# A change to a kernel

A Trainium2 kernel in Tile for eight cores. Each change is traced through the code before it is run; then its result is given, and at the end why.

## The inputs

From the reference program:

~~~python
kernel_name = 'mk_adj_preln_d2_adj_r2_608ef7'
_drawn_inputs = setup_float32
def setup_float32(seed: int=0):
    np.random.seed(seed)
    _w = jnp.asarray
    def _rec_inputs():
        import jax
        import jax.numpy as jnp
        _gk = jax.random.key(0)
        x = -0.0002928 + 1 * jax.random.normal(jax.random.fold_in(_gk, 1), (4096, 256), jnp.float32)
        _a = jax.random.bernoulli(jax.random.fold_in(_gk, 2), 0.000976562, (4096, 4096))
        _a = jnp.logical_or(_a, jnp.swapaxes(_a, -1, -2))
        _a = jnp.logical_or(_a, jnp.eye(4096, dtype=bool))
        _af = _a.astype(jnp.float32)
        adj = _af
        return (x, adj)
    x, adj = _rec_inputs()
    def _L0_gnn_setup():
        import jax, jax.numpy as jnp
        import numpy as np
        N = 4096
        D = 256
        L = 2
        NEG_SLOPE = 0.01
        def _gat_layer(x, W, adj):
            proj = x @ W
            Wh, Ws = jnp.split(proj, 2, axis=-1)
            scores = Wh @ Ws.T
            a = jax.nn.softmax(scores, axis=-1) * adj
            out = a @ Wh
            out = out + x
            return jax.nn.leaky_relu(out, NEG_SLOPE)
        key = jax.random.key(0)
        k1, k2, k3 = jax.random.split(key, 3)
        inputs = jax.random.normal(k1, (N, D), dtype=jnp.float32)
        adj = jax.random.randint(k2, (N, N), 0, 2).astype(jnp.float32)
        W_stack = jax.random.normal(k3, (L, D, 2 * D), dtype=jnp.float32) * (1.0 / np.sqrt(D))
        return {'inputs': inputs, 'adj': adj, 'W_stack': W_stack}
    _L0_gnn_all = _L0_gnn_setup()
    _L0_gnn_in = {k: v for k, v in _L0_gnn_all.items() if k in ('W_stack',)}
    del _L0_gnn_all
    def _L1_gnn_setup():
        import jax, jax.numpy as jnp
        import numpy as np
        N = 4096
        IN_C = 256
        OUT_C = 256
        key = jax.random.key(0)
        k1, k2, k3 = jax.random.split(key, 3)
        adj_matrix = jax.random.uniform(k1, (N, N), dtype=jnp.float32)
        x = jax.random.uniform(k2, (N, IN_C), dtype=jnp.float32)
        weight = jax.random.uniform(k3, (IN_C, OUT_C), dtype=jnp.float32) / 4 - 0.125
        return {'x': x, 'adj_matrix': adj_matrix, 'weight': weight}
    _L1_gnn_all = _L1_gnn_setup()
    _L1_gnn_in = {k: v for k, v in _L1_gnn_all.items() if k in ('weight',)}
    del _L1_gnn_all
    return {'x': x, 'adj': adj, 'L0_gnn_W_stack': _L0_gnn_in['W_stack'], 'L1_gnn_weight': _L1_gnn_in['weight']}
def setup_float32(seed=0):
    import zlib
    import numpy as np
    out = dict(_drawn_inputs(seed))
    spreads = {}
    factors = {'L0_gnn_W_stack': 3.848}
    for name, (base, spread) in spreads.items():
        noise = np.random.default_rng([zlib.crc32(name.encode()), seed]).standard_normal(out[name].shape)
        drawn = base * np.exp(spread * noise) if base else spread * noise
        out[name] = jnp.asarray(drawn.astype(out[name].dtype))
    for name, factor in factors.items():
        out[name] = (out[name] * factor).astype(out[name].dtype)
    return out
def setup_inputs():
    return {k: jnp.asarray(v).astype(jnp.bfloat16) for k, v in setup_float32(0).items()}
~~~

## The kernel

This version passes the check below.

~~~python
from contextlib import ExitStack
import concourse.bass as bass
import concourse.tile as tile
from concourse import mybir
BF = mybir.dt.bfloat16
HF = mybir.dt.float16
F32 = mybir.dt.float32
AF = mybir.ActivationFunctionType
ALU = mybir.AluOpType
AX = mybir.AxisListType
ET = mybir.EngineType
N, D, R, T = 4096, 256, 8, 4
P = 128
EPS = 1e-5
SLOPE = 0.01
def input_shard_spec():
    rows = (("core_a", "core_b", "hbm"), None)
    return {"x": rows, "adj": rows}
def kernel(tc, ins, outs):
    nc = tc.nc
    out = outs[0]
    with ExitStack() as es_:
        pool = lambda name, bufs: es_.enter_context(tc.sbuf_pool(name=name, bufs=bufs))
        pspool = lambda name, bufs: es_.enter_context(tc.psum_pool(name=name, bufs=bufs))
        const, keep, work, ework = pool("const", 1), pool("keep", 1), pool("work", 2), pool("ework", 3)
        adjp, small, snd_p, hTp = pool("adjp", 4), pool("small", 3), pool("snd_p", 4), pool("hTp", 4)
        ps_s, ps_t, ps_o = pspool("ps_s", 4), pspool("ps_t", 2), pspool("ps_o", 2)
        kv = [[keep.tile([P, R, 512], HF, name=f"kv{l}_{c}") for c in range(T)] for l in range(2)]
        gg = [keep.tile([P, R, D], HF, name=f"gg{c}") for c in range(T)]
        og = [kv[0][c][:, 0:4, :].rearrange("p a (b f) -> p (a b) f", b=2).bitcast(BF) for c in range(T)]
        cc = es_.enter_context(tc.collective(
            replica_groups=[list(range(R))], shared_outs=[a[:] for a in (*kv[0], *kv[1], *gg)], sems=16,
        ))
        es_.enter_context(tc.manual_schedule(engines={ET.PE, ET.DVE, ET.Activation, ET.Pool, ET.SP}))
        nc.scalar.preload_act_table_set("natural_log_exp_and_others")
        x0 = keep.tile([P, T, D], BF, name="x0")
        nc.sync.dma_start(out=x0[:], in_=ins["x"].rearrange("(t p) d -> p t d", p=P))
        wst = [const.tile([P, 2, 512], BF, name=f"wst{l}") for l in range(2)]
        wv = ins["L0_gnn_W_stack"].rearrange("l (k p) e -> l p k e", p=P)
        nc.sync.dma_start(out=wst[0][:], in_=wv[0])
        adj = [None] * T
        def load_adj(t, q=None, h=None):
            q = q or nc.gpsimd
            if h != 1:
                adj[t] = adjp.tile([P, N], BF, name="adj")
            src = ins["adj"][t * P:(t + 1) * P, :]
            if h is None:
                q.dma_start(out=adj[t][:], in_=src)
                return
            cut = lambda a: a.rearrange("p (r h f) -> p r h f", r=R, h=2)[:, :, h, :]
            q.dma_start(out=cut(adj[t][:]), in_=cut(src))
        load_adj(0, nc.sync)
        load_adj(1, nc.sync, 0)
        zw = const.tile([P, 512], BF, name="zw")
        nc.vector.memset(zw[:], 0.0)
        ident = const.tile([P, P], BF, name="ident")
        nc.gpsimd.memset(ident[:], 0.0)
        nc.gpsimd.affine_select(
            out=ident[:], in_=ident[:], compare_op=ALU.not_equal, fill=1.0, base=0,
            pattern=[[-1, P]], channel_multiplier=1,
        )
        identh = const.tile([P, P], HF, name="identh")
        nc.vector.tensor_copy(identh[:], ident[:])
        eps_t = const.tile([P, 1], F32, name="eps_t")
        nc.vector.memset(eps_t[:], EPS)
        warm = ps_o.tile([P, 512], F32, name="o")
        def keep_warm(k):
            for _ in range(k):
                nc.tensor.matmul(warm[:], zw[:, 0:P], zw[:], start=True, stop=True)
        keep_warm(9)
        at = [[keep.tile([P, R, P], BF, name=f"at{t}_{c}") for c in range(T)] for t in range(T)]
        resid = [[keep.tile([P, D], HF, name=f"res{t}") for t in range(T)]] * 2
        xr = [keep.tile([P, D], F32, name=f"xr{t}") for t in range(T)]
        qt = [[keep.tile([P, 2, P], HF, name=f"qt{t}") for t in range(T)]] * 2
        yown = [keep.tile([P, D], HF, name=f"yown{t}") for t in range(T)]
        dinv = keep.tile([P, T], F32, name="dinv")
        ldinv = keep.tile([P, T], F32, name="ldinv")
        deg = keep.tile([P, T], F32, name="deg")
        degh = keep.tile([P, T, 4], F32, name="degh")
        nc.vector.memset(degh[:], 0.0)
        def bcast(dst, src, sem):
            dst = dst if isinstance(dst, bass.AP) else dst[:]
            inc = cc.remote_dma_broadcast_einops(dst, src[:], remote_sem=cc.sems[sem], repeat="R p f -> S p R f")
            cc.wait_inc(cc.sems[sem], inc, acquire=[dst])
        def proj_a(l, t, early=False):
            tp = ps_s.tile([P, 2, P], HF, name="s") if early else ps_t.tile([P, 2, P], HF, name="tp")
            for k in range(2):
                nc.tensor.transpose(tp[:, k, :], resid[l][t][:, k * P:(k + 1) * P], identh[:])
            hT = hTp.tile([P, 2, P], HF, name="hT")
            nc.vector.tensor_copy(hT[:], tp[:])
            return hT
        def proj_b(l, t, hT, early=False):
            pj = ps_s.tile([P, 512], F32, name="s") if early else ps_t.tile([P, 512], F32, name="tp")
            for k in range(2):
                nc.tensor.matmul(pj[:, 0:D], hT[:, k, :], wst[l][:, k, 0:D], start=k == 0, stop=k == 1)
            for m in range(2):
                for k in range(2):
                    nc.tensor.matmul(
                        pj[:, D + m * P:D + (m + 1) * P], wst[l][:, k, D + m * P:D + (m + 1) * P], hT[:, k, :],
                        start=k == 0, stop=k == 1,
                    )
            snd = snd_p.tile([P, 512], HF, name="snd")
            nc.scalar.activation(out=snd[:], in_=pj[:], func=AF.Copy)
            bcast(kv[l][t], snd, l * T + t)
            return snd
        def proj_c(l, t, snd):
            tq = ps_t.tile([P, 2, P], HF, name="tp")
            for k in range(2):
                nc.tensor.transpose(tq[:, k, :], snd[:, k * P:(k + 1) * P], identh[:])
            nc.vector.tensor_copy(qt[l][t][:], tq[:])
        def adj_tr(t, c, dve=False):
            tp = ps_t.tile([P, R, P], BF, name="tp")
            for r in range(R):
                o = r * 512 + c * P
                nc.tensor.transpose(tp[:, r, :], adj[t][:, o:o + P], ident[:])
            if dve:
                nc.vector.tensor_copy(at[t][c][:], tp[:])
            else:
                nc.scalar.activation(out=at[t][c][:], in_=tp[:], func=AF.Copy)
        mv = small.tile([P, T, 2], F32, name="mv0")
        lv = small.tile([P, T], F32, name="lv0")
        sc = small.tile([P, T], F32, name="sc0")
        cent = [work.tile([P, D], F32, name="f32p" if t % 2 else "f32w") for t in range(T)]
        def ln_bn(t):
            bst = small.tile([P, 6], F32, name="ln_st")
            nc.vector.bn_stats(out=bst[:], in_=x0[:, t, :])
            nc.vector.bn_aggr(out=mv[:, t, :], in_=bst[:])
        def ln_rstd(a, b):
            nc.scalar.activation(out=lv[:, a:b], in_=mv[:, a:b, 1], func=AF.Ln, bias=eps_t[:])
            nc.scalar.activation(out=sc[:, a:b], in_=lv[:, a:b], func=AF.Exp, scale=-0.5)
        def ln_cent(t):
            nc.vector.tensor_scalar(
                out=cent[t][:], in0=x0[:, t, :], scalar1=mv[:, t, 0:1], scalar2=0.0, op0=ALU.subtract, op1=ALU.max
            )
        def ln_mul(t):
            nc.vector.tensor_scalar(out=resid[0][t][:], in0=cent[t][:], scalar1=sc[:, t:t + 1], scalar2=None, op0=ALU.mult)
        ln_bn(0)
        ln_rstd(0, 1)
        ln_cent(0)
        ln_bn(1)
        ln_mul(0)
        hT0 = proj_a(0, 0, True)
        ln_bn(2)
        ln_bn(3)
        ln_rstd(1, T)
        snds = [proj_b(0, 0, hT0, True)]
        keep_warm(7)
        for t in range(1, T):
            ln_cent(t)
        for t in range(1, T):
            ln_mul(t)
        hTs = [proj_a(0, t, True) for t in range(1, T)]
        proj_c(0, 0, snds[0])
        for t in range(1, T):
            snds.append(proj_b(0, t, hTs[t - 1], True))
            if t > 1:
                proj_c(0, t - 1, snds[t - 1])
        load_adj(1, h=1)
        load_adj(2)
        nc.gpsimd.dma_start(out=wst[1][:], in_=wv[1])
        wg = const.tile([P, 2, D], BF, name="wg")
        nc.gpsimd.dma_start(out=wg[:], in_=ins["L1_gnn_weight"].rearrange("(k p) e -> p k e", p=P))
        load_adj(3)
        adj_tr(0, 0)
        da = [keep.tile([P, D], F32, name=f"da{t}") for t in (1, 2)]
        djunk = const.tile([P, 1024], BF, name="djunk")
        djunk2 = const.tile([P, 1024], BF, name="djunk2")
        def degree_dve(t, h):
            nc.vector.tensor_scalar(
                out=djunk[:], in0=adj[t][:, h * 1024:(h + 1) * 1024], scalar1=1.0, scalar2=0.0,
                op0=ALU.mult, op1=ALU.add, accum_out=degh[:, t, h:h + 1],
            )
        def degree_act(t, h):
            nc.scalar.activation(
                out=djunk2[:], in_=adj[t][:, h * 1024:(h + 1) * 1024], func=AF.Copy, accum_out=degh[:, t, h:h + 1]
            )
        def degree_pool(t, b):
            a = da[t - 1]
            nc.gpsimd.tensor_tensor(
                out=a[:], in0=adj[t][:, 0:D] if b == 1 else a[:], in1=adj[t][:, b * D:(b + 1) * D], op=ALU.add
            )
        st = {}
        def s_stage(l, t, c):
            s = [ps_s.tile([P, 512], F32, name="s") for _ in range(2)]
            if (l, t) not in st:
                st[l, t] = dict(nm=small.tile([P, T], F32, name="nm"), ls=small.tile([P, 2 * T], F32, name="ls"), obs=[], n=0)
            d = st[l, t]
            i = d["n"]
            d["n"] += 1
            nm = d["nm"]
            hm = small.tile([P, 2], F32, name="hm")
            for h in range(2):
                for k in range(2):
                    nc.tensor.matmul(
                        s[h][:], qt[l][t][:, k, :],
                        kv[l][c][:, h * 4:(h + 1) * 4, D + k * P:D + (k + 1) * P], start=k == 0, stop=k == 1,
                    )
                nc.vector.reduce_max(hm[:, h:h + 1], s[h][:], axis=AX.X, negate=True)
            nc.vector.tensor_tensor(out=nm[:, i:i + 1], in0=hm[:, 0:1], in1=hm[:, 1:2], op=ALU.min)
            e = [ework.tile([P, 512], HF, name=f"e{h}") for h in range(2)]
            for h in range(2):
                nc.scalar.activation(
                    out=e[h][:], in_=s[h][:], func=AF.Exp, bias=nm[:, i:i + 1], accum_out=d["ls"][:, h * T + i:h * T + i + 1]
                )
            return e
        def t_stage(l, t, c, e):
            tp = ps_t.tile([P, R, P], HF, name="tp")
            for r in range(R):
                nc.tensor.transpose(tp[:, r, :], e[r // 4][:, (r % 4) * P:(r % 4 + 1) * P], identh[:])
            pt = ework.tile([P, R, P], HF, name="pt")
            nc.vector.tensor_tensor(out=pt[:], in0=tp[:], in1=at[t][c][:], op=ALU.mult)
            return pt
        def o_stage(l, t, c, pt):
            o = ps_o.tile([P, D], F32, name="o")
            for r in range(R):
                nc.tensor.matmul(o[:], pt[:, r, :], kv[l][c][:, r, 0:D], start=r == 0, stop=r == R - 1)
            obs = st[l, t]["obs"]
            if len(obs) < T - 1 or t < 2:
                ob = work.tile([P, D], F32, name=f"ob{len(obs)}")
                nc.scalar.activation(out=ob[:], in_=o[:], func=AF.Copy)
                obs.append(ob)
                return None
            return o
        def weights_a(l, t):
            d = st[l, t]
            d["nmin"] = small.tile([P, 1], F32, name="nmin")
            nc.vector.tensor_reduce(out=d["nmin"][:], in_=d["nm"][:], axis=AX.X, op=ALU.min)
            d["w"] = small.tile([P, 2, T], F32, name="w")
            for h in range(2):
                nc.scalar.activation(out=d["w"][:, h, :], in_=d["nm"][:], func=AF.Exp, scale=-1.0, bias=d["nmin"][:])
        def weights_b(l, t):
            d = st[l, t]
            junk = small.tile([P, 2 * T], F32, name="junk")
            lt = small.tile([P, 1], F32, name="lt")
            nc.vector.scalar_tensor_tensor(
                out=junk[:], in0=d["w"][:].rearrange("p h c -> p (h c)"), scalar=1.0, in1=d["ls"][:],
                op0=ALU.mult, op1=ALU.mult, accum_out=lt[:],
            )
            rl = small.tile([P, 1], F32, name="rl")
            nc.vector.reciprocal(rl[:], lt[:])
            wl = small.tile([P, T], F32, name="wl")
            nc.vector.tensor_scalar(out=wl[:], in0=d["w"][:, 0, :], scalar1=rl[:], scalar2=None, op0=ALU.mult)
            d["wl"] = wl
            d["acc"] = resid[l][t]
        def partial(l, t, i):
            d = st[l, t]
            na = hTp.tile([P, D], F32, name="acc")
            if t >= 2 and i == T - 2:
                nc.vector.scalar_tensor_tensor(
                    out=na[:], in0=d["obs"][i][:], scalar=d["wl"][:, i:i + 1], in1=d["acc"][:], op0=ALU.mult, op1=ALU.add
                )
            else:
                ob = d["obs"][i]
                nc.gpsimd.tensor_scalar(
                    out=ob[:], in0=ob[:], scalar1=d["wl"][:, i:i + 1], scalar2=0.0, op0=ALU.mult, op1=ALU.add
                )
                nc.gpsimd.tensor_tensor(out=na[:], in0=ob[:], in1=d["acc"][:], op=ALU.add)
            d["acc"] = na
        def finish(l, t, o):
            d = st[l, t]
            if o is None:
                pre = d["acc"]
            else:
                pre = work.tile([P, D], F32, name="f32p")
                nc.vector.scalar_tensor_tensor(
                    out=pre[:], in0=o[:], scalar=d["wl"][:, T - 1:T], in1=d["acc"][:], op0=ALU.mult, op1=ALU.add
                )
            if l == 0:
                nc.vector.scalar_tensor_tensor(out=resid[1][t][:], in0=pre[:], scalar=SLOPE, in1=pre[:], op0=ALU.mult, op1=ALU.max)
                return
            xo = work.tile([P, D], F32, name="f32w")
            if t >= 2:
                nc.vector.scalar_tensor_tensor(out=xo[:], in0=pre[:], scalar=SLOPE, in1=pre[:], op0=ALU.mult, op1=ALU.max)
                nc.vector.tensor_tensor(out=xr[t][:], in0=xo[:], in1=x0[:, t, :], op=ALU.add)
            else:
                nc.scalar.activation(out=xo[:], in_=pre[:], func=AF.Relu, scale=1.0 - SLOPE)
                nc.gpsimd.tensor_scalar(out=pre[:], in0=pre[:], scalar1=SLOPE, scalar2=0.0, op0=ALU.mult, op1=ALU.add)
                nc.gpsimd.tensor_tensor(out=pre[:], in0=pre[:], in1=x0[:, t, :], op=ALU.add)
                nc.gpsimd.tensor_tensor(out=xr[t][:], in0=xo[:], in1=pre[:], op=ALU.add)
        def finish_f(t):
            d = st[1, t]
            bst = small.tile([P, 6], F32, name="ln_st")
            nc.vector.bn_stats(out=bst[:], in_=xr[t][:])
            mv = small.tile([P, 2], F32, name="g_mv")
            nc.vector.bn_aggr(out=mv[:], in_=bst[:])
            lv = small.tile([P, 1], F32, name="g_lv")
            nc.scalar.activation(out=lv[:], in_=mv[:, 1:2], func=AF.Ln, bias=eps_t[:])
            sc = small.tile([P, 1], F32, name="g_sc")
            nc.scalar.activation(out=sc[:], in_=lv[:], func=AF.Exp, scale=-0.5, bias=ldinv[:, t:t + 1])
            d["g"] = (mv, sc)
        def finish_g(t):
            mv, sc = st[1, t]["g"]
            nb = small.tile([P, 1], F32, name="g_nb")
            nc.vector.scalar_tensor_tensor(out=nb[:], in0=mv[:, 0:1], scalar=-1.0, in1=sc[:], op0=ALU.mult, op1=ALU.mult)
            g = work.tile([P, D], HF, name="g")
            nc.scalar.activation(out=g[:], in_=xr[t][:], func=AF.Relu, scale=sc[:], bias=nb[:])
            return g
        def y_a(t, g):
            tp = ps_t.tile([P, 2, P], HF, name="tp")
            for k in range(2):
                nc.tensor.transpose(tp[:, k, :], g[:, k * P:(k + 1) * P], identh[:])
            gT = hTp.tile([P, 2, P], HF, name="hT")
            nc.vector.tensor_copy(gT[:], tp[:])
            return gT
        def y_b(t, gT):
            py = ps_t.tile([P, D], F32, name="tp")
            for k in range(2):
                nc.tensor.matmul(py[:], gT[:, k, :], wg[:, k, :], start=k == 0, stop=k == 1)
            nc.scalar.activation(out=yown[t][:], in_=py[:], func=AF.Copy)
            bcast(gg[t], yown[t], 8 + t)
        order = ((0, 0), (1, 0), (0, 1), (1, 1), (0, 2), (1, 2), (0, 3), (2, 0), (1, 3), (2, 1), (2, 2), (2, 3))
        items = [(l, *a) for l in range(2) for a in (*order, *((3, c) for c in range(T)))]
        last_of = {(l, t): max(n for n, i in enumerate(items) if i[:2] == (l, t)) for l in range(2) for t in range(T)}
        zt = [None] * T
        def z_own(t):
            zt[t] = ps_s.tile([P, D], F32, name="s")
            nc.tensor.matmul(zt[t][:], identh[:], yown[t][:], start=True, stop=False)
        def z_part(t, c):
            for r in range(R):
                nc.tensor.matmul(
                    zt[t][:], at[t][c][:, r, :], gg[c][:, r, :], start=False, stop=c == T - 1 and r == R - 1
                )
        def z_fin(t):
            rl = work.tile([P, D], F32, name="f32w")
            nc.scalar.activation(out=rl[:], in_=zt[t][:], func=AF.Relu, scale=dinv[:, t:t + 1])
            fo = work.tile([P, D], BF, name="fo")
            nc.vector.tensor_tensor(out=fo[:], in0=rl[:], in1=xr[t][:], op=ALU.add)
            bcast(og[t], fo, 12 + t)
            nc.sync.dma_start(out=out.rearrange("(r t p) d -> t p r d", r=R, t=T)[t], in_=og[t])
        dq = [(t, h) for t in range(1, T) for h in range(4)]
        aq = [(t, c) for t in range(2, T) for c in range(T)]
        NI = len(items)
        es, pts = {}, {}
        es[0] = s_stage(*items[0])
        proj_c(0, 3, snds[3])
        adj_tr(1, 0, True)
        es[1] = s_stage(*items[1])
        adj_tr(0, 1, True)
        adj_tr(1, 1, True)
        dq = [(t, b) for t in (1, 2) for b in range(1, N // D)]
        def t_step(n):
            pts[n] = t_stage(*items[n], es.pop(n))
        stages = []
        def run_stages():
            ready = list(stages)
            stages.clear()
            for kind, t_, arg in ready:
                if kind[0] == "w":
                    stages.append((kind[1:], t_, arg))
                elif kind == "l":
                    l_, t_ = t_
                    finish(l_, t_, None)
                    stages.append((("wa", "wwf")[l_], t_, None))
                elif kind == "a":
                    stages.append(("b", t_, proj_a(1, t_)))
                elif kind == "b":
                    stages.append(("c", t_, proj_b(1, t_, arg)))
                elif kind == "c":
                    proj_c(1, t_, arg)
                elif kind == "f":
                    stages.append(("g", t_, finish_f(t_)))
                elif kind == "g":
                    stages.append(("wya", t_, finish_g(t_)))
                elif kind == "ya":
                    stages.append(("yb", t_, y_a(t_, arg)))
                else:
                    y_b(t_, arg)
        ends = {last_of[k]: k for k in last_of}
        for n in range(NI + 1):
            lt_prev, lt_cur, lt_next = ends.get(n - 1), ends.get(n), ends.get(n + 1)
            run_stages()
            if lt_next:
                weights_a(*lt_next)
            if lt_cur:
                weights_b(*lt_cur)
                partial(*lt_cur, 0)
                partial(*lt_cur, 1)
            if n < 2:
                t_step(n)
                adj_tr(0, n + 2, n == 1)
                degree_dve(0, 2 * n)
                degree_dve(0, 2 * n + 1)
            if n + 2 < NI:
                es[n + 2] = s_stage(*items[n + 2])
            if 2 <= n < NI:
                t_step(n)
            run_stages()
            if n >= 31:
                z_own(n - 31)
                z_part(n - 31, 0)
            if n >= 1:
                if lt_prev and lt_prev[1] >= 2:
                    partial(*lt_prev, T - 2)
                o = o_stage(*items[n - 1], pts.pop(n - 1))
                if lt_cur and lt_cur[1] < 2:
                    partial(*lt_cur, T - 2)
                if o is not None:
                    finish(*lt_prev, o)
                    stages.append((("wa", "f")[lt_prev[0]], lt_prev[1], None))
                elif lt_prev:
                    partial(*lt_prev, T - 1)
                    stages.append(("wl", lt_prev, None))
            if 1 <= n < 3:
                adj_tr(1, n + 1)
            if n >= 5 and aq:
                adj_tr(*aq.pop(0), n % 2 == 0)
            for _ in range(2):
                if n >= 3 and dq:
                    degree_pool(*dq.pop(0))
            if 12 <= n < 16:
                (degree_dve if n % 2 else degree_act)(3, n - 12)
            if n == 22:
                for t in (1, 2):
                    nc.vector.reduce_sum(degh[:, t, 0:1], da[t - 1][:], axis=AX.X)
                nc.vector.reduce_sum(deg[:], degh[:], axis=AX.X)
                d1 = small.tile([P, T], F32, name="d1")
                nc.scalar.activation(out=d1[:], in_=deg[:], func=AF.Ln, bias=1.0)
                nc.scalar.activation(out=dinv[:], in_=d1[:], func=AF.Exp, scale=-0.5)
                nc.scalar.activation(out=ldinv[:], in_=d1[:], func=AF.Copy, scale=-0.5)
        finish_f(T - 1)
        g3 = finish_g(T - 1)
        z_part(0, 1)
        z_part(1, 1)
        gT3 = y_a(T - 1, g3)
        z_part(0, 2)
        y_b(T - 1, gT3)
        z_part(1, 2)
        z_own(2)
        z_own(3)
        for c in range(3):
            z_part(2, c)
        for t in range(3):
            z_part(t, 3)
            z_fin(t)
        for c in range(4):
            z_part(3, c)
        z_fin(3)
~~~

## The check

Each version is built for the chip and then run in the instruction-level simulator with its race detector on. The run must end, and the outputs must be finite and agree with the reference within bounds. A version can fail by a data race, a semaphore race, a deadlock, NaN or inf, wrong values, a read of memory that it has not written, or a refusal by the build. The simulator fills memory that was never written with NaN and refuses most reads of bytes that still belong to an earlier tile. Tile gives a tile its slot at its first write; tiles of one tag take their slots in the order in which the code first writes them, while other ready work may be reordered; a deadlock over slots is found when the kernel is built.

## Change 1, to the kernel above

~~~diff
--- before.py
+++ after.py
@@ -179,6 +179,7 @@
             nc.gpsimd.tensor_tensor(
                 out=a[:], in0=adj[t][:, 0:D] if b == 1 else a[:], in1=adj[t][:, b * D:(b + 1) * D], op=ALU.add
             )
+        direct = ((0, T - 1), (1, T - 2), (1, T - 1))
         st = {}
         def s_stage(l, t, c):
             s = [ps_s.tile([P, 512], F32, name="s") for _ in range(2)]
@@ -215,7 +216,7 @@
             for r in range(R):
                 nc.tensor.matmul(o[:], pt[:, r, :], kv[l][c][:, r, 0:D], start=r == 0, stop=r == R - 1)
             obs = st[l, t]["obs"]
-            if len(obs) < T - 1 or t < 2:
+            if len(obs) < T - 1 or (l, t) not in direct:
                 ob = work.tile([P, D], F32, name=f"ob{len(obs)}")
                 nc.scalar.activation(out=ob[:], in_=o[:], func=AF.Copy)
                 obs.append(ob)
@@ -245,7 +246,7 @@
         def partial(l, t, i):
             d = st[l, t]
             na = hTp.tile([P, D], F32, name="acc")
-            if t >= 2 and i == T - 2:
+            if (l, t) == (1, T - 1) and i == T - 2:
                 nc.vector.scalar_tensor_tensor(
                     out=na[:], in0=d["obs"][i][:], scalar=d["wl"][:, i:i + 1], in1=d["acc"][:], op0=ALU.mult, op1=ALU.add
                 )
@@ -267,7 +268,10 @@
                 )
             if l == 0:
                 nc.vector.scalar_tensor_tensor(out=resid[1][t][:], in0=pre[:], scalar=SLOPE, in1=pre[:], op0=ALU.mult, op1=ALU.max)
-                return
+            else:
+                d["pre"] = pre
+        def finish_x(t):
+            pre = st[1, t]["pre"]
             xo = work.tile([P, D], F32, name="f32w")
             if t >= 2:
                 nc.vector.scalar_tensor_tensor(out=xo[:], in0=pre[:], scalar=SLOPE, in1=pre[:], op0=ALU.mult, op1=ALU.max)
@@ -350,7 +354,12 @@
                 elif kind == "l":
                     l_, t_ = t_
                     finish(l_, t_, None)
+                    if l_:
+                        finish_x(t_)
                     stages.append((("wa", "wwf")[l_], t_, None))
+                elif kind == "x":
+                    finish_x(t_)
+                    stages.append(("g", t_, finish_f(t_)))
                 elif kind == "a":
                     stages.append(("b", t_, proj_a(1, t_)))
                 elif kind == "b":
@@ -360,7 +369,7 @@
                 elif kind == "f":
                     stages.append(("g", t_, finish_f(t_)))
                 elif kind == "g":
-                    stages.append(("wya", t_, finish_g(t_)))
+                    stages.append(("ya" if t_ == 2 else "wya", t_, finish_g(t_)))
                 elif kind == "ya":
                     stages.append(("yb", t_, y_a(t_, arg)))
                 else:
@@ -389,19 +398,19 @@
                 z_own(n - 31)
                 z_part(n - 31, 0)
             if n >= 1:
-                if lt_prev and lt_prev[1] >= 2:
+                if lt_prev == (1, T - 1):
                     partial(*lt_prev, T - 2)
                 o = o_stage(*items[n - 1], pts.pop(n - 1))
-                if lt_cur and lt_cur[1] < 2:
+                if lt_cur and lt_cur != (1, T - 1):
                     partial(*lt_cur, T - 2)
                 if o is not None:
                     finish(*lt_prev, o)
-                    stages.append((("wa", "f")[lt_prev[0]], lt_prev[1], None))
+                    stages.append((("wa", "wx")[lt_prev[0]], lt_prev[1], None))
                 elif lt_prev:
                     partial(*lt_prev, T - 1)
                     stages.append(("wl", lt_prev, None))
-            if 1 <= n < 3:
-                adj_tr(1, n + 1)
+            if 3 <= n < 5:
+                adj_tr(1, n - 1)
             if n >= 5 and aq:
                 adj_tr(*aq.pop(0), n % 2 == 0)
             for _ in range(2):
@@ -417,21 +426,25 @@
                 nc.scalar.activation(out=d1[:], in_=deg[:], func=AF.Ln, bias=1.0)
                 nc.scalar.activation(out=dinv[:], in_=d1[:], func=AF.Exp, scale=-0.5)
                 nc.scalar.activation(out=ldinv[:], in_=d1[:], func=AF.Copy, scale=-0.5)
+        finish_x(T - 1)
         finish_f(T - 1)
         g3 = finish_g(T - 1)
         z_part(0, 1)
         z_part(1, 1)
+        z_part(0, 2)
         gT3 = y_a(T - 1, g3)
-        z_part(0, 2)
+        z_own(2)
+        z_own(3)
         y_b(T - 1, gT3)
         z_part(1, 2)
-        z_own(2)
-        z_own(3)
-        for c in range(3):
-            z_part(2, c)
-        for t in range(3):
+        z_part(2, 0)
+        z_part(2, 1)
+        for t in range(2):
             z_part(t, 3)
             z_fin(t)
+        z_part(2, 2)
+        z_part(2, 3)
+        z_fin(2)
         for c in range(4):
             z_part(3, c)
         z_fin(3)
~~~

### Trace

1. Hunks in order.
 - `direct` names (0,3), (1,2), (1,3).
 - `o_stage` now copies the fourth `o` to tag `ob3` also for (0,2).
 - `partial` keeps the vector form for (1,3), i=2 only.
 - `finish` for l=1 stores `d["pre"]`; the rest becomes `finish_x` (tags `f32w`, `f32p`, `acc`, tiles `xr`).
 - `run_stages` gains kind "x", calls `finish_x` under "l", and gives t=2 "ya" rather than "wya".
 - The loop moves `partial(…, T-2)` and `adj_tr(1, 2)` / `adj_tr(1, 3)`, and stages "wx".
 - The tail reorders `z_own`, `z_part`, `y_b` and `z_fin` (PSUM tags `s` and `tp`, tiles `yown`, `gg`, semaphores 11 and 12 to 15).

2. Item numbers. The order gives last items (0,0)=6, (0,1)=8, (0,2)=11, (0,3)=15, and for layer 1: 22, 24, 27, 31. NI is 32, and the loop runs n=0..32. `o_stage` in trip n handles item n-1.

3. Does (0,2) still get its fourth partial? At n=11 `weights_b`, partials 0 and 1 run; `o_stage(items[10])` appends `obs[2]`; then `lt_cur != (1, T - 1)` gives partial 2. At n=12 item 11 finds `len(obs)` = 3 and `(0,2) not in direct`, so `ob3` is written and None returned. `elif lt_prev` runs `partial(…, 3)` and stages "wl". At n=13 the first `run_stages` makes it "l"; the second runs `finish(0,2,None)` and stages "wa". At n=14 `proj_a`; at n=15 `proj_b`, then `proj_c`. The first layer-1 item with c=2 is item 20, whose `s_stage` runs at n=18, after the broadcast. `qt[2]` is shared by the layers, but its last layer-0 use is `s_stage(items[11])` at n=9. The later chain therefore arrives in time.

4. Slots of `ob3` (two). Writers: (0,0) at n=7, (0,1) at n=9, (0,2) at n=12, (1,0) at n=23, (1,1) at n=25. Each is read by `partial(…, T - 1)` in its own trip, long before the slot comes round two writers later. Tag `acc` has four slots: (0,2) takes four at n=11 and 12, and `finish` reads the last at n=13, before (0,3) takes any at n=15. No cycle arises.

5. (0,3): at n=15 partials 0 and 1, `o_stage(items[14])` appending `obs[2]`, then partial 2 on Pool. All operands `ob`, `acc`, `wl` are SBUF, so Pool may touch them. At n=16 the direct path calls `finish(0,3,o)`, which reads `d["acc"]` from partial 2. Each index exists when read.

6. (1,2): at n=27 partials 0, 1, 2 run; at n=28 `o` comes back and `finish` writes `f32p` and sets `d["pre"]`, staging "wx". At n=29 the first pass strips the "w"; the second runs `finish_x(2)` and `finish_f(2)`. At n=30 "g" gives "ya", then `y_a`. At n=31 `y_b(2)`. `yown[2]` and `gg[2]` are thus sent at n=31, before the tail reads them. `f32p` for (1,3) at n=32 has its own slot of two, so `d["pre"]` of t=2 is not overwritten early.

7. (1,0) and (1,1): "l" now calls `finish` and then `finish_x(t_)`, where `t_` has been rebound by `l_, t_ = t_`; `d["pre"]` is set one line earlier. For (1,0), `finish_x` runs at n=24, reading and overwriting its fourth `acc`. By then (1,1) has taken the two oldest slots; its fourth `acc`, at n=25, takes a slot whose earlier tile has had its last use, with Tile ordering the release. This fits in the four slots.

8. (1,3): at n=31 the guard skips partial 2; at n=32 `lt_prev == (1, T - 1)` runs it on Vector, then `finish` sets `pre`. The staged "wx" is never run, but the tail calls `finish_x(T - 1)` itself before `finish_f(T - 1)`. `xr[3]` is written before `bn_stats` reads it.

9. `adj_tr(1, n - 1)` at n=3 and 4 writes `at[1][2]` and `at[1][3]`. Their first readers are `t_step(5)` at n=5 and `t_step(8)` at n=8. Both follow.

10. Tail, PSUM slots. Tag `s` has four slots. `z_own(0)` at n=31 and `z_own(1)` at n=32 hold two; `z_own(2)` and `z_own(3)` take the other two, whose last readers are the Exp activations of item 31, issued at n=29. Space is not the trouble, and each accumulation has a bank of its own.

11. Tail, data. `z_own(t)` issues `nc.tensor.matmul(zt[t][:], identh[:], yown[t][:], start=True, stop=False)`. Who writes `yown[3]`? A search over the printed lines finds one writer: in `y_b`, `nc.scalar.activation(out=yown[t][:], in_=py[:], func=AF.Copy)`. For t=3, `y_b` is called once, as `y_b(T - 1, gT3)`; no staged kind reaches it, since the (1,3) entry stays in `stages` as "wx".

12. The new tail order is `gT3 = y_a(T - 1, g3)`, `z_own(2)`, `z_own(3)`, `y_b(T - 1, gT3)`. In the old tail `y_b` preceded both `z_own` calls. So the matmul of `z_own(3)` now reads `yown[3]` before its only write is issued. `yown[3]` is a `keep` tile with its own name and no memset. Could Tile's dependency make the read wait? Dependencies follow the code's order, and `manual_schedule` names every engine; a later write becomes at most a write after this read. TensorE starts its matmuls in program order, as the Trainium skill states, and the matmuls of `y_b` come after this one. Nothing can put the data there first.

13. `z_own(2)` reads `yown[2]`, written at n=31 in step 6, so only t=3 is hit. The rest of the tail: `z_part(0, 2)` reads `gg[2]`, sent at n=31; `z_part(t, 3)` follows `y_b(T - 1, …)`, which sends `gg[3]`; `z_fin(2)` follows parts 0 to 3 of tile 2, and `stop` falls on c=3 for each. These are in order.

14. Consequence: the read touches bytes of a tile that has no write yet, either refused for having no written slot or found as unwritten memory. Were it let through, NaN would enter `zt[3]` and stay there through the accumulation, reaching `z_fin(3)`; that is later than the read itself.

15. Weighing: the stage changes of steps 3 to 9 hold. The one fault is `z_own(3)` placed above `y_b(T - 1, gT3)`, certain on every schedule. The forecast is a failure on the read of unwritten `yown[3]`, with a NaN report or a slot complaint as less likely forms.

Verdict before the run: it reads memory that it has not written, or goes out of bounds (chance of passing: 3 in 100).

### Result

The version read memory that it had not written, or went out of bounds.

~~~text
concourse.bass_interp.WorkerFailure: Worker process crashed during simulation: 1 (exit code 1), 2 (exit code 1), 3 (exit code 1), 4 (exit code 1), 5 (exit code 1), 8 (exit code 1)
Worker 1 raised RuntimeError: Attempt to read data for sbuf tensor yown3_206 (id: 58) accessed memory that's uninitialized
(The other workers' errors are in this exception's `raised`, and on stderr.)
~~~

## Trying a fix

Step 12 found this fault: worker 1's `yown3_206` (id 58) is `yown[3]`, read by `z_own(3)` before `y_b(T - 1, gT3)` writes it. A repair must put that write first; swapping the two calls keeps `z_own(2)` early. The other `z_own` calls follow their writes.

~~~diff
--- before.py
+++ after.py
@@ -435,6 +435,6 @@
         gT3 = y_a(T - 1, g3)
         z_own(2)
+        y_b(T - 1, gT3)
         z_own(3)
-        y_b(T - 1, gT3)
         z_part(1, 2)
         z_part(2, 0)
~~~

`y_b` now writes `yown[3]` before `z_own(3)` reads it, and Tile makes the matmul wait for that copy. The count of `s` slots stays four, and `zt[3]` opens before every `z_part(3, c)`. The first fault could have hidden one in the moved `z_part` and `z_fin` calls or in the later (0, 2) chain, but their data and slots are ordered, so a pass is likely. Chance of passing: 90 in 100.

The patched version passed the check.

The pass confirms that the swap cures the fault in the simulator; the patched version was not run on a chip. The swap adds no explicit wait, but TensorE runs its matmuls in program order, so `z_part(1, 2)` and the matmuls after it now stand behind `z_own(3)`, which waits for the copy into `yown[3]`. Given up is issuing `z_own(3)` ahead of the matmuls of `y_b(T - 1, gT3)`; `z_own(2)` stays early and the rest of the change is kept. By the code, any place between that `y_b` call and `z_part(3, 0)` would serve.

## Why change 1 failed

The rule, from the code and the message: the first read of a buffer must come after its write in the code, because dependencies follow code order and a later write can only be held behind the read. In the original kernel `z_own(3)` stood after `y_b(T - 1, gT3)`.

A chip would be harmed too (not run): by the code, `zt[3]` would start from leftover bytes, without its own term.

The trace in hindsight. Steps 11 and 12 decided it, and both hold. The item numbers (6, 8, 11, 15, 22, 24, 27, 31), the trip of `y_b(2)` and the slots of `s` recount the same. Step 14 left open whether the read would be refused for having no written slot or found as unwritten memory, and put any NaN later; the message settles it as a read of uninitialized memory. The patched version keeps the changes of steps 3 to 9, so its pass supports them together in the simulator, though none was tested alone.

To carry over. When calls are reordered in a kernel, find for each moved call what writes the parts of every tile it reads and check that those writes still stand above it, for each index separately: here t=2 was ready and t=3 was not.
